# A change to a kernel

A Trainium2 kernel in raw Bass. Each change is traced through the code before it is run; then its result is given, and at the end why.

## The inputs

From the reference program:

~~~python
kernel_name = 'mk_flamingo_gated_d1_seqx_r8_f135c0'
~~~

The reference program's inputs, by name, type and shape:

~~~text
x: float32 [4, 256, 256]
ctx_1024: float32 [4, 256, 128]
g_xattn: float32 [1]
g_ffn: float32 [1]
L0_xattn_in_proj_w: float32 [256, 128]
L0_xattn_conv_w: float32 [256, 4]
L0_xattn_conv_b: float32 [256]
L0_xattn_x_proj_w: float32 [40, 256]
L0_xattn_dt_proj_w: float32 [256, 8]
L0_xattn_dt_proj_b: float32 [256]
L0_xattn_A_log: float32 [256, 16]
L0_xattn_D: float32 [256]
L0_ffn_w_gate: float32 [256, 1024]
L0_ffn_w_up: float32 [256, 1024]
L0_ffn_w_down: float32 [1024, 256]
~~~

## The kernel

This version passes the check below. Parts that the changes do not touch are left out, as marked.

~~~python
from contextlib import ExitStack
import concourse.bass as bass
from concourse import mybir
B, L, D_CTX, D_IN, NS, DR, TAPS, HID = 4, 256, 128, 256, 16, 8, 4, 1024
P = 128
C = D_IN // P
ES = P // NS
GROUPS = D_IN // ES
UNITS = GROUPS // 2
QUADS = 4
SETS = GROUPS // C // QUADS
KB = D_IN // P
IC = HID // (4 * P)
EPS = 1e-5
N_DECAY = 6
N_STATE = 4
N_PROD = 6
SPREAD_AHEAD = 4
T, A, V, G, S = "tensor", "scalar", "vector", "gpsimd", "sync"
ALL = (T, A, V, G, S)
FRONT = ("context", "conv", "gate_in", "b_wide", "c_wide", "step_low", "step", "softplus", "delta", "halves")
def order():
    steps = [(ALL, s) for s in (
        [("load",), ("masks",), ("taps",), ("project",), ("context", 0)] + [("conv", 0, q) for q in range(4)]
        + [("gate_in", 0), ("step_low", 0), ("step", 0), ("b_wide", 0), ("c_wide", 0), ("tables",), ("softplus", 0), ("delta", 0),
           ("halves", 0, 0), ("halves", 0, 1), ("context", 1), ("ahead",)])]
    front = {n: [] for n in range(B * UNITS)}
    behind = {n: [] for n in range(B * UNITS)}
    def put(n, engines, *step):
        (front if step[0] in FRONT else behind)[n].append((engines, step))
    for b in range(B):
        first = UNITS * b
        n = first - UNITS
        if b >= 1:
            if b >= 2:
                put(n - 1, ALL, "context", b)
            for q in range(4):
                put(n + q, (T,), "conv", b, q)
            put(n + 4, (A,), "gate_in", b)
            put(n + 5, (T,), "b_wide", b)
            put(n + 5, (A,), "b_wide", b)
# ... lines 42 to 49 left out
            put(n + 11, (A, V, S), "halves", b, 1)
        if b == 0:
            for i in range(4):
                put(6 + 2 * i, (A, G), "split_up", i)
        n = first + UNITS
        put(first + 11, (V, G), "finish", b, 0)
        if b == B - 1:
# ... lines 57 to 64 left out
        gate = n + (7 if quick else 8)
        for i in range(4):
            put(gate + i // (1 + quick), (T, A), "gate", b, i)
        up = gate + (2 if quick else 4)
# ... lines 69 to 78 left out
            put(k + 3, (V,), "wins", b, c, 0)
            put(k + 3, (V,), "wins", b, c, 1)
        if quick:
            put(n + 15, (T,), "down", b, 0)
            continue
        for i in range(3):
            put(n + 22 + i, (T,), "down", b, i)
# ... lines 86 to 90 left out
        steps.append((ALL, ("unit", n // UNITS, n % UNITS)))
        steps += front[n] + behind[n]
    last = B - 1
    steps += [((T,), ("flush",)), ((V, G), ("finish", last, 1)), ((T,), ("down", last - 1, 1)), ((T, V, S), ("down", last - 1, 2)),
              ((T, V, G), ("residual", last))]
    steps += [((T,), ("down", last - 1, k)) for k in range(3, 6)]
    steps += [(ALL, s) for s in (
        [("norm", last), ("normed", last)]
        + [("gate", last, i) for i in range(4)] + [("up", last, i) for i in range(2)] + [("compare", last, 0)]
        + [("up", last, i) for i in range(2, 4)]
        + [("wins", last, 0, 0), ("wins", last, 0, 1), ("compare", last, 1)]
        + [("wins", last, 1, 0), ("wins", last, 1, 1)])]
    steps += [((V, S), ("down", last - 1, 5))] + [(ALL, ("down", last, k)) for k in range(6)]
    return steps
def banks(steps):
    used, at, turn = [[], [], []], {}, 0
    for engines, s in steps:
        kind = s[0]
        if T not in engines:
            continue
        if kind in ("b_wide", "c_wide", "step_low") and s[1] == 0:
            keys, bank = [s], 1 if kind == "step_low" else 0
        elif kind in ("context", "b_wide", "c_wide", "step_low", "step") or (kind == "conv" and s[2] == 0):
            keys, bank = [s[:2] if kind == "conv" else s], 2
        elif kind == "project":
            keys, bank = [("project", i) for i in range(3)], 2
        elif kind in ("residual", "normed"):
            keys, bank = [s], 0
        elif kind in ("gate", "up", "wins"):
            keys, bank = [s], None
        elif kind == "taps":
            keys, bank = [("taps", i) for i in range(2)], None
        elif kind == "down" and s[2] % 3 == 0:
            keys, bank = [("down", s[1], s[2] // 3)], 2 if s[1] in (B - 3, B - 2) else 1 + s[2] // 3
        else:
            continue
        for key in keys:
            n = bank
            if n is None:
                n, turn = turn, 1 - turn
            at[key] = (n, len(used[n]), used[n][-1] if used[n] else None)
            used[n].append(key)
    return at
def group(k, half):
    within = k % (UNITS // C)
    quad = 2 * (within % 2) + half
    return quad * SETS + within // 2, quad
def gated_block(nc, x, ctx_in, g_mix, g_ffn, in_w, conv_w, conv_b, xproj_w, step_w, step_b, a_log, skip,
                w_gate, w_up, w_down, out):
    F32, BF16, F32R = mybir.dt.float32, mybir.dt.bfloat16, mybir.dt.float32r
    ALU, ACT = mybir.AluOpType, mybir.ActivationFunctionType
    STEPS = order()
    BANK = banks(STEPS)
    with ExitStack() as stack:
        def sb(name, shape, dt=F32):
            return stack.enter_context(nc.sbuf_tensor(name, shape, dt))
        def sem(name):
            return stack.enter_context(nc.semaphore(name))
# ... lines 149 to 157 left out
        a_log_sb = sb("a_log_sb", [GROUPS, P])
        gains_sb = sb("gains_sb", [P, 2])
        up_raw = sb("up_raw", [P, KB, 2, HID])
        down_sb = sb("down_sb", [P, IC, 4, D_IN])
        ident = sb("ident", [P, P])
        plus_b = sb("plus_b", [P, P], BF16)
        minus_b = sb("minus_b", [P, P], BF16)
        spread_r = sb("spread_r", [P, ES, P], F32R)
        gather = sb("gather", [P, SETS, 32])
        power = sb("power", [P, C])
        in_taps = sb("in_taps", [P, TAPS, D_IN])
        xproj_t = sb("xproj_t", [P, C, DR + 2 * NS])
        b_wide = sb("b_wide", [P, C, P])
        c_wide = sb("c_wide", [P, C, P])
# ... lines 172 to 175 left out
        up_hi = sb("up_hi", [P, KB, 2, 4, D_IN], F32R)
        up_lo = sb("up_lo", [P, KB, 2, 4, D_IN], F32R)
# ... lines 178 to 186 left out
        low = sb("low", [DR, 2, L])
# ... lines 188 to 195 left out
        delta = sb("delta", [P, C, L])
        du = sb("du", [P, C, L])
        delta_h = sb("delta_h", [P, 2, 2, C, L], F32R)
        du_h = sb("du_h", [P, 2, 2, C, L], F32R)
# ... lines 200 to 211 left out
        gate_s = up_raw[:, 0].rearrange("p w (j t) -> p w j t", j=4)
# ... lines 213 to 219 left out
        dec_ps = [stack.enter_context(nc.psum_tensor(f"dec_ps{i}", [P, 2, L], F32)) for i in range(2)]
        drv_ps = [stack.enter_context(nc.psum_tensor(f"drv_ps{i}", [P, 2, L], F32)) for i in range(2)]
        y_ps = stack.enter_context(nc.psum_tensor("y_ps", [P, C, L], F32))
        work = [stack.enter_context(nc.psum_tensor(f"work{i}", [P, 2, L], F32)) for i in range(3)]
        ctx_loaded = [sem(f"ctx_loaded{b}") for b in range(B)]
        x_loaded = [sem(f"x_loaded{b}") for b in range(B)]
        taps_loaded, proj_loaded, small_loaded = sem("taps_loaded"), sem("proj_loaded"), sem("small_loaded")
        up_loaded, down_loaded = sem("up_loaded"), sem("down_loaded")
        stored = [sem(f"stored{i}") for i in range(4)]
        blank, masks_ready, pads_ready = sem("blank"), sem("masks_ready"), sem("pads_ready")
        masks_cast, diags_ready, taps_ready = sem("masks_cast"), sem("diags_ready"), sem("taps_ready")
        project_ready, a_raw, a_ready, gains_ready = sem("project_ready"), sem("a_raw"), sem("a_ready"), sem("gains_ready")
        hi_ready, lo_ready = sem("hi_ready"), sem("lo_ready")
        filled = [sem(f"filled{i}") for i in range(3)]
        ctx_turned = sem("ctx_turned")
        x_stats, x_moments, x_veps, x_rstd, x_shift = (sem(n) for n in ("x_stats", "x_moments", "x_veps", "x_rstd", "x_shift"))
        u_ready, z_ready, b_ready, c_ready, low_ready = (sem(n) for n in ("u_ready", "z_ready", "b_ready", "c_ready", "low_ready"))
# ... lines 237 to 239 left out
        delta_hi, delta_lo, du_hi, du_lo = (sem(n) for n in ("delta_hi", "delta_lo", "du_hi", "du_lo"))
        delta_moved, du_moved = sem("delta_moved"), sem("du_moved")
# ... lines 242 to 246 left out
        xnt_hi_ready, xnt_lo_ready, gate_out, gate_ready, h_ready, h_abs_ready = (
            sem(n) for n in ("xnt_hi_ready", "xnt_lo_ready", "gate_out", "gate_ready", "h_ready", "h_abs_ready"))
# ... lines 249 to 251 left out
        def steps_of(engine):
            return [step for engines, step in STEPS if engine in engines]
        def has(eng, key):
            n, before, _ = BANK[key]
            eng.wait_ge(filled[n], before + 1)
            return work[n]
        def last_read(key):
            kind, b = key[0], key[1]
            if kind == "wins":
                return kept_ready, 8 * b + 4 * key[2] + 2 * key[3] + 2
            return {
                "taps": lambda: (taps_ready, b + 1), "project": lambda: (project_ready, b + 1),
                "context": lambda: (ctx_turned, b + 1), "conv": lambda: (u_ready, b + 1),
                "b_wide": lambda: (b_ready, b + 1), "c_wide": lambda: (c_ready, b + 1), "step_low": lambda: (low_ready, b + 1),
                "step": lambda: (pos_ready, b + 1), "residual": lambda: (x2_ready, C * (b + 1)),
                "normed": lambda: (xnt_lo_ready, b + 1), "gate": lambda: (gate_out, 4 * b + key[2] + 1),
                "up": lambda: (h_ready, 4 * b + key[2] + 1), "down": lambda: (result_ready, 2 * b + key[2] + 1),
            }[kind]()
        def index(b, k):
            return UNITS * b + k
        @block.sync
        def _(sp):
            sp.dma_start(in_w_sb[:], in_w.rearrange("(c p) d -> p c d", p=P)).then_inc(taps_loaded, 16)
            sp.dma_start(conv_w_sb[:], conv_w.rearrange("(c p) k -> p c k", p=P)).then_inc(taps_loaded, 16)
            sp.dma_start(ctx_sb[:, 0], ctx_in[0].rearrange("(c p) d -> p c d", p=P)).then_inc(ctx_loaded[0], 16)
            sp.dma_start(xproj_sb[:], xproj_w).then_inc(proj_loaded, 16)
            sp.dma_start(step_w_sb[:], step_w.rearrange("(c p) r -> p c r", p=P)).then_inc(proj_loaded, 16)
            sp.dma_start(a_log_sb[:], a_log.rearrange("(g e) n -> g (e n)", e=ES)).then_inc(proj_loaded, 16)
            for dst, src in ((conv_b_sb, conv_b), (step_b_sb, step_b), (skip_sb, skip)):
                sp.dma_start(dst[:], src.rearrange("(c p) -> p c", p=P), allow_slow_non_contiguous=True).then_inc(small_loaded, 16)
            sp.dma_start(gains_sb[:, 0:1], g_mix[None, :].broadcast_to([P, 1])).then_inc(small_loaded, 16)
            sp.dma_start(gains_sb[:, 1:2], g_ffn[None, :].broadcast_to([P, 1])).then_inc(small_loaded, 16)
            sp.dma_start(x_sb[:, 0], x[0].rearrange("(c p) d -> p c d", p=P)).then_inc(x_loaded[0], 16)
            for b in range(1, B):
                sp.dma_start(ctx_sb[:, b], ctx_in[b].rearrange("(c p) d -> p c d", p=P)).then_inc(ctx_loaded[b], 16)
                sp.dma_start(x_sb[:, b], x[b].rearrange("(c p) d -> p c d", p=P)).then_inc(x_loaded[b], 16)
            sp.dma_start(up_raw[:, :, 0], w_gate.rearrange("(k p) i -> p k i", p=P)).then_inc(up_loaded, 16)
            sp.dma_start(up_raw[:, :, 1], w_up.rearrange("(k p) i -> p k i", p=P)).then_inc(up_loaded, 16)
            sp.dma_start(down_sb[:], w_down.rearrange("(c p j) n -> p c j n", p=P, j=4)).then_inc(down_loaded, 16)
            for step in steps_of(S):
                if step[0] == "halves":
# ... lines 293 to 296 left out
                    if b >= 2:
                        sp.wait_ge(used, UNITS * (b - 1))
                    for part, ready in ((0, hi), (1, lo)):
                        sp.wait_ge(ready, b + 1)
                        for q in range(2):
                            to = 64 * (q ^ part)
                            sp.dma_start(dst[to:to + 64, b % 2, q].bitcast(F32),
                                         parts[64 * q:64 * q + 64, part].bitcast(F32)).then_inc(done, 16)
                elif step[0] == "down" and step[2] % 3 == 2:
                    b, tt = step[1], step[2] // 3
                    sp.wait_ge(result_ready, 2 * b + tt + 1)
                    sp.dma_start(out[b, tt * P:(tt + 1) * P], result[:, b % 2, tt]).then_inc(stored[2 * (b % 2) + tt], 16)
            for i in range(4):
                sp.wait_ge(stored[i], 16 * B // 2)
        @block.gpsimd
        def _(pool):
            for step in steps_of(G):
                kind, b = step[0], step[1] if len(step) > 1 else None
                if kind == "masks":
                    pool.memset(ident[:], 0.0).then_inc(blank, 1)
                    pool.memset(ctx_t[:, :, 0:TAPS - 1], 0.0).then_inc(pads_ready, 1)
                    pool.memset(spread_f[:], 0.0).then_inc(blank, 1)
                    pool.memset(gather[:], 1.0).then_inc(blank, 1)
                    pool.memset(power[:], -0.5).then_inc(pads_ready, 1)
                    pool.memset(decay[:, :, :, 0:1], 0.0).then_inc(zero_col, 1)
                    pool.wait_ge(blank, 3)
                    pool.affine_select(out=ident[:], in_=ident[:], compare_op=ALU.not_equal, fill=1.0, base=0,
                                       pattern=[[-1, P]], channel_multiplier=1).then_inc(masks_ready, 1)
                    wide = spread_f[:].rearrange("p g (e n) -> p g e n", n=NS)
                    for rows, base in ((0, 0), (1, -64)):
                        pool.affine_select(out=wide, in_=wide, compare_op=ALU.not_equal, fill=1.0, base=base,
                                           pattern=[[-ES, ES], [-1, ES], [0, NS]],
                                           channel_multiplier=1).then_inc(masks_ready, 1)
                        pool.wait_ge(masks_ready, 2 + rows)
                    pool.affine_select(out=gather[:], in_=gather[:], compare_op=ALU.is_ge, fill=0.0, base=0,
                                       pattern=[[P, SETS], [-NS, 32]], channel_multiplier=1).then_inc(masks_ready, 1)
                    pool.wait_ge(masks_ready, 4)
                    pool.affine_select(out=gather[:], in_=gather[:], compare_op=ALU.is_ge, fill=0.0, base=NS - 1,
                                       pattern=[[-P, SETS], [NS, 32]], channel_multiplier=-1).then_inc(masks_ready, 1)
                elif kind == "context":
                    pool.wait_ge(pads_ready, 2)
                    pool.wait_ge(x_veps, b + 1)
                    pool.tensor_tensor(rstd[:, b], veps[:, b], power[:], ALU.pow).then_inc(x_rstd, 1)
                elif kind == "split_up":
                    k, w = divmod(step[1], 2)
                    pool.wait_ge(hi_ready, step[1] + 1)
                    pool.tensor_tensor(up_lo[:, k, w], up_raw[:, k, w].rearrange("p (g j) -> p j g", j=4),
                                       up_hi[:, k, w].bitcast(F32), ALU.subtract).then_inc(lo_ready, 1)
                elif kind == "softplus":
                    pool.wait_ge(pos_ready, b + 1)
                    if b:
                        pool.wait_ge(back_ready, b + 1)
                        pool.tensor_tensor(sp_lost[:], sp_exp[:], sp_back[:], ALU.subtract).then_inc(lost_ready, 1)
                    pool.wait_ge(lost_ready, b + 1)
                    pool.tensor_tensor(sp_abs[:], sp_pos[:], sp_lost[:], ALU.add).then_inc(sum_ready, 1)
                elif kind == "delta" and b:
                    pool.wait_ge(ln_ready, b + 1)
                    pool.wait_ge(sum_ready, b + 1)
                    pool.wait_ge(delta_hi, b)
                    pool.wait_ge(delta_lo, b)
                    pool.tensor_tensor(delta[:], sp_abs[:], sp_ln[:], ALU.add).then_inc(delta_ready, 1)
                    pool.wait_ge(delta_ready, b + 1)
                    if b:
                        pool.wait_ge(du_hi, b)
                        pool.wait_ge(du_lo, b)
                    pool.tensor_tensor(du[:], delta[:], u[:, b % 2], ALU.mult).then_inc(du_ready, 1)
                elif kind == "unit":
                    n = index(*step[1:])
# ... lines 365 to 380 left out
        def _(act):
# ... lines 382 to 394 left out
            for step in steps_of(A):
# ... lines 396 to 411 left out
                elif kind == "context":
# ... lines 413 to 417 left out
                    act.activation(ctx_t[:, b % 2, TAPS - 1:], bank[:].rearrange("p a t -> p (a t)")[:, 0:L],
                                   ACT.Copy).then_inc(ctx_turned, 1)
                elif kind == "gate_in":
                    act.preload_act_table_set("silu_and_others")
# ... lines 422 to 437 left out
                elif kind in ("b_wide", "c_wide"):
                    bank = has(act, step)
                    i = 0 if kind == "b_wide" else 1
                    if b >= 2:
                        act.wait_ge((scanned, prod_ready)[i], UNITS * (b - 1))
                    act.activation(bc[:, b % 2, i], bank[:, 0], ACT.Copy).then_inc((b_ready, c_ready)[i], 1)
                elif kind == "step_low":
                    bank = has(act, step)
                    act.activation(low[:, b % 2], bank[0:DR, 0], ACT.Copy).then_inc(low_ready, 1)
                elif kind == "softplus":
                    bank = has(act, ("step", b))
                    if b:
# ... lines 450 to 462 left out
                elif kind == "halves":
                    src, parts, ready, done, moved = (
                        (delta, delta_parts, delta_ready, delta_hi, delta_moved), (du, du_parts, du_ready, du_hi, du_moved))[step[2]]
                    act.wait_ge(ready, b + 1)
                    if b:
                        act.wait_ge(moved, 64 * b)
                    act.activation(parts[:, 0], src[:], ACT.Copy).then_inc(done, 1)
                elif kind == "tables":
                    act.wait_ge(project_ready, 3)
                    act.activation(a_neg[:], a_exp[:], ACT.Exp).then_inc(a_raw, 1)
                    act.wait_ge(a_raw, 1)
                    act.activation(a_exp[:], a_neg[:], ACT.Copy, scale=-1.0).then_inc(a_raw, 1)
                    act.wait_ge(a_raw, 2)
                    act.activation(a_neg[:], a_exp[:], ACT.Copy).then_inc(a_ready, 1)
                    act.wait_ge(a_ready, 1)
                elif kind == "ahead":
# ... lines 479 to 484 left out
                elif kind == "split_up":
                    k, w = divmod(step[1], 2)
                    act.wait_ge(up_loaded, 32)
                    act.activation(up_hi[:, k, w], up_raw[:, k, w].rearrange("p (g j) -> p j g", j=4),
                                   ACT.Copy).then_inc(hi_ready, 1)
                elif kind == "normed":
                    bank = has(act, step)
                    if b:
                        has(act, ("up", b - 1, 3))
                    act.activation(xnt_hi[:], bank[:], ACT.Copy).then_inc(xnt_hi_ready, 1)
                elif kind == "gate":
                    i = step[2]
                    bank = has(act, step)
                    if b:
                        act.wait_ge(h_ready, 4 * (b - 1) + i + 1)
                    act.activation(gate_s[:, i // 2, 2 * (i % 2):2 * (i % 2) + 2], bank[:],
                                   ACT.Copy).then_inc(gate_out, 1)
                    if b == B - 1:
                        if i == 0:
                            act.preload_act_table_set("silu_and_others")
                        act.wait_ge(gate_out, 4 * b + i + 1)
                        act.activation(gate_s[:, i // 2, 2 * (i % 2):2 * (i % 2) + 2],
                                       gate_s[:, i // 2, 2 * (i % 2):2 * (i % 2) + 2], ACT.Silu).then_inc(gate_ready, 1)
                elif kind == "silu":
                    act.preload_act_table_set("silu_and_others")
                    for i in range(4):
                        act.wait_ge(gate_out, 4 * b + i + 1)
                        act.activation(gate_s[:, i // 2, 2 * (i % 2):2 * (i % 2) + 2],
                                       gate_s[:, i // 2, 2 * (i % 2):2 * (i % 2) + 2], ACT.Silu).then_inc(gate_ready, 1)
                    act.preload_act_table_set("natural_log_exp_and_others")
                elif kind == "compare":
# ... lines 516 to 521 left out
        def _(dve):
            for step in steps_of(V):
                kind, b = step[0], step[1] if len(step) > 1 else None
                if kind == "taps":
                    dve.wait_ge(taps_loaded, 32)
                    dve.wait_ge(masks_ready, 1)
                    for c in range(C):
                        for k in range(TAPS):
                            last = dve.tensor_scalar(taps_d[:, c, k], ident[:], conv_w_sb[:, c, k:k + 1], None, ALU.mult)
                        last.then_inc(diags_ready, 1)
                elif kind == "project":
                    bank = has(dve, ("project", 0))
                    W = DR + 2 * NS
# ... lines 535 to 538 left out
                    dve.tensor_copy(c_wide[:].rearrange("p c (e n) -> p c e n", n=NS),
                                    src[:, :, None, DR + NS:W].broadcast_to([P, C, ES, NS])).then_inc(project_ready, 1)
                    bank = has(dve, ("project", 1))
                    dve.tensor_copy(step_wt[:], bank[0:DR].rearrange("p a t -> p (a t)")[:, 0:D_IN]).then_inc(project_ready, 1)
                elif kind == "context":
                    dve.wait_ge(x_loaded[b], 16)
# ... lines 545 to 549 left out
                    dve.wait_ge(x_moments, C * (b + 1))
                    dve.tensor_scalar(veps[:, b], moments[:, b, :, 1], EPS, None, ALU.add).then_inc(x_veps, 1)
                    dve.wait_ge(x_rstd, b + 1)
                    dve.scalar_tensor_tensor(shift[:, b], moments[:, b, :, 0], -1.0, rstd[:, b], ALU.mult,
                                             ALU.mult).then_inc(x_shift, 1)
                elif kind == "softplus":
                    dve.wait_ge(exp_ready, b + 1)
                    dve.tensor_scalar(sp_back[:], sp_exp[:], 1.0, 1.0, ALU.add, ALU.subtract).then_inc(back_ready, 1)
                    dve.wait_ge(back_ready, b + 1)
                    if b == 0:
                        dve.tensor_tensor(sp_lost[:], sp_exp[:], sp_back[:], ALU.subtract).then_inc(lost_ready, 1)
                elif kind == "delta" and b == 0:
                    dve.wait_ge(ln_ready, b + 1)
                    dve.wait_ge(sum_ready, b + 1)
                    dve.tensor_tensor(delta[:], sp_abs[:], sp_ln[:], ALU.add).then_inc(delta_ready, 1)
                    dve.wait_ge(delta_ready, 1)
                    dve.tensor_tensor(du[:], delta[:], u[:, 0], ALU.mult).then_inc(du_ready, 1)
                elif kind == "halves":
                    src, parts, hi, done = ((delta, delta_parts, delta_hi, delta_lo), (du, du_parts, du_hi, du_lo))[step[2]]
                    dve.wait_ge(hi, b + 1)
                    dve.tensor_tensor(parts[:, 1], src[:], parts[:, 0].bitcast(F32), ALU.subtract).then_inc(done, 1)
                elif kind == "unit":
                    n = index(*step[1:])
                    dve.wait_ge(du_spread, n + 1)
# ... lines 574 to 585 left out
                elif kind == "finish":
                    c = step[2]
                    n = C * b + c
                    dve.wait_ge(summed, UNITS // 2 // C * (n + 1))
                    dve.wait_ge(u_ready, b + 1)
                    if b:
# ... lines 592 to 659 left out
        def _(pe):
            def take(key):
                n, _, prior = BANK[key]
                if prior:
                    pe.wait_ge(*last_read(prior))
                return work[n]
            def spread(n, src, dst, ready):
                b, k = divmod(n, UNITS)
                c = k // (UNITS // C)
                for half in range(2):
                    g, quad = group(k, half)
                    last = pe.matmul(dst[n % 2][:, half], spread_r[:, g % ES], src[:, b % 2, quad // 2, c],
                                     start=True, stop=True)
                last.then_inc(ready, 1)
            def spread_delta(n):
                if n % UNITS == 0:
                    pe.wait_ge(delta_moved, 64 * (n // UNITS + 1))
                if n >= 2:
                    pe.wait_ge(decay_ready, n - 1)
                spread(n, delta_h, dec_ps, delta_spread)
            def spread_du(n):
                if n % UNITS == 0:
                    pe.wait_ge(du_moved, 64 * (n // UNITS + 1))
                if n >= 2:
                    pe.wait_ge(scanned, n - 1)
                spread(n, du_h, drv_ps, du_spread)
            def sum_states(s):
                b, r = divmod(s, UNITS // 2)
                c, r = divmod(r, SETS)
                pe.wait_ge(prod_ready, 2 * s + 2)
                if r == 0 and s >= SETS:
                    pe.wait_ge(skip_added, C * b + c)
                for quad in range(QUADS):
                    n = 2 * s + quad // 2
                    last = pe.matmul(y_ps[32 * quad:32 * quad + 32, c], gather[:, r], prod[:, n % N_PROD, quad % 2],
                                     start=(r == 0), stop=(r == SETS - 1), tile_position=(0, 32 * quad))
                last.then_inc(summed, 1)
            for step in steps_of(T):
                kind, b = step[0], step[1] if len(step) > 1 else None
                if kind == "taps":
                    for i in range(2):
                        bank = take(("taps", i))
                        for k in range(2):
                            for c in range(C):
                                pe.wait_ge(diags_ready, c + 1)
                                last = pe.matmul(bank[:, k, c * P:(c + 1) * P], in_w_sb[:, c], taps_d[:, c, 2 * i + k],
                                                 start=True, stop=True)
                        last.then_inc(filled[BANK["taps", i][0]], 1)
                elif kind == "project":
                    pe.wait_ge(proj_loaded, 16 * 3)
                    bank = take(("project", 0))
                    W = DR + 2 * NS
                    for c in range(C):
                        last = pe.transpose(bank[:, c, 0:W], xproj_sb[:, c * P:(c + 1) * P], ident[0:W, 0:W])
                    last.then_inc(filled[2], 1)
                    bank = take(("project", 1))
                    for c in range(C):
                        last = pe.transpose(bank[0:DR, 0, c * P:(c + 1) * P], step_w_sb[:, c], ident[:])
                    last.then_inc(filled[2], 1)
                    bank = take(("project", 2))
                    pe.transpose(bank[:, 0, 0:GROUPS], a_log_sb[:], ident[0:GROUPS, 0:GROUPS]).then_inc(filled[2], 1)
                elif kind == "context":
                    pe.wait_ge(ctx_loaded[b], 16)
                    bank = take(step)
                    for c in range(C):
                        last = pe.transpose(bank[:, 0, c * P:(c + 1) * P], ctx_sb[:, b, c], ident[:])
                    last.then_inc(filled[2], 1)
                elif kind == "conv":
                    q = step[2]
                    c = q // 2
                    if q == 0:
                        take(("conv", b))
                        pe.wait_ge(ctx_turned, b + 1)
                        pe.wait_ge(pads_ready, 1)
                        if b == 0:
                            pe.wait_ge(taps_ready, 2)
# ... lines 736 to 739 left out
                    if q == 3:
                        last.then_inc(filled[BANK["conv", b][0]], 1)
                elif kind in ("b_wide", "c_wide"):
                    pe.wait_ge(u_ready, b + 1)
                    bank = take(step)
                    for c in range(C):
                        last = pe.matmul(bank[:, 0], (b_wide if kind == "b_wide" else c_wide)[:, c], u[:, b % 2, c],
                                         start=(c == 0), stop=(c == C - 1))
                    last.then_inc(filled[BANK[step][0]], 1)
                elif kind == "step_low":
                    pe.wait_ge(u_ready, b + 1)
# ... lines 751 to 753 left out
                    for c in range(C):
                        last = pe.matmul(bank[0:DR, 0], xproj_t[:, c, 0:DR], u[:, b % 2, c], start=(c == 0), stop=(c == C - 1))
                    last.then_inc(filled[BANK[step][0]], 1)
                elif kind == "step":
                    pe.wait_ge(low_ready, b + 1)
                    bank = take(step)
                    for c in range(C):
                        last = pe.matmul(bank[:, c], step_wt[:, c * P:(c + 1) * P], low[:, b % 2], start=True, stop=True)
                    last.then_inc(filled[2], 1)
                elif kind == "ahead":
                    pe.wait_ge(masks_cast, 3)
                    for n in range(SPREAD_AHEAD):
                        spread_delta(n)
                    spread_du(0)
                elif kind == "unit":
                    n = index(*step[1:])
                    if n + 1 < UNITS * B:
# ... lines 771 to 778 left out
                elif kind == "residual":
                    pe.wait_ge(mixed_ready, C * (b + 1))
                    bank = take(step)
                    for lt in range(C):
                        for c in range(C):
                            last = pe.transpose(bank[:, lt, c * P:(c + 1) * P], mixed[:, c, lt * P:(lt + 1) * P], ident[:])
                    last.then_inc(filled[BANK[step][0]], 1)
                elif kind == "normed":
                    pe.wait_ge(xn_ready, C * (b + 1))
                    bank = take(step)
                    for k in range(KB):
                        for lt in range(C):
                            last = pe.transpose(bank[:, k, lt * P:(lt + 1) * P], xn[:, lt, k * P:(k + 1) * P], ident[:])
                    last.then_inc(filled[BANK[step][0]], 1)
                elif kind in ("gate", "up"):
                    i, w = step[2], 0 if kind == "gate" else 1
# ... lines 795 to 836 left out
_INS = ['x', 'ctx_1024', 'g_xattn', 'g_ffn', 'L0_xattn_in_proj_w', 'L0_xattn_conv_w', 'L0_xattn_conv_b',
        'L0_xattn_x_proj_w', 'L0_xattn_dt_proj_w', 'L0_xattn_dt_proj_b', 'L0_xattn_A_log', 'L0_xattn_D',
        'L0_ffn_w_gate', 'L0_ffn_w_up', 'L0_ffn_w_down']
def kernel(**inputs):
# ... lines 841 to 845 left out
    for name in _INS:
        a = _np.ascontiguousarray(inputs[name])
        arrays[f"in_{name}_dram"] = a
        args.append(nc.dram_tensor(f"in_{name}_dram", a.shape, mybir.dt.from_np(a.dtype), kind="ExternalInput").ap())
    args.append(nc.dram_tensor("out_dram", (B, L, D_IN), mybir.dt.float32, kind="ExternalOutput").ap())
# ... lines 851 to 854 left out
~~~

## The check

Each version is built for the chip and then run in the instruction-level simulator with its race detector on. The run must end, and the outputs must be finite and agree with the reference within bounds. A version can fail by a data race, a semaphore race, a deadlock, NaN or inf, wrong values, a read of memory that it has not written, or a refusal by the build. The simulator fills memory that was never written with NaN and refuses most reads of bytes that still belong to an earlier tile.

## Change 1, to the kernel above

~~~diff
--- before.py
+++ after.py
@@ -15,15 +15,18 @@
 N_DECAY = 6
 N_STATE = 4
 N_PROD = 6
-SPREAD_AHEAD = 4
+WARM = 40
+SPREAD_AHEAD = 6
 T, A, V, G, S = "tensor", "scalar", "vector", "gpsimd", "sync"
 ALL = (T, A, V, G, S)
 FRONT = ("context", "conv", "gate_in", "b_wide", "c_wide", "step_low", "step", "softplus", "delta", "halves")
 def order():
-    steps = [(ALL, s) for s in (
-        [("load",), ("masks",), ("taps",), ("project",), ("context", 0)] + [("conv", 0, q) for q in range(4)]
-        + [("gate_in", 0), ("step_low", 0), ("step", 0), ("b_wide", 0), ("c_wide", 0), ("tables",), ("softplus", 0), ("delta", 0),
-           ("halves", 0, 0), ("halves", 0, 1), ("context", 1), ("ahead",)])]
+    steps = [(ALL, ("load",)), (ALL, ("masks",)), ((T, A), ("context", 0)), (ALL, ("taps",))]
+    steps += [((T,), ("conv", 0, q)) for q in range(4)]
+    steps += [((T, V), ("project",)), ((A,), ("gate_in", 0)), ((T, A, V), ("step_low", 0)), ((T, A), ("step", 0)),
+              (ALL, ("softplus", 0)), ((A,), ("project",)), ((A,), ("tables",)), ((T, A), ("b_wide", 0)),
+              (ALL, ("delta", 0)), (ALL, ("halves", 0, 0)), (ALL, ("halves", 0, 1)), ((T, A), ("c_wide", 0)),
+              (ALL, ("ahead",)), ((V, G), ("context", 0)), (ALL, ("context", 1))]
     front = {n: [] for n in range(B * UNITS)}
     behind = {n: [] for n in range(B * UNITS)}
     def put(n, engines, *step):
@@ -35,7 +38,7 @@
             if b >= 2:
                 put(n - 1, ALL, "context", b)
             for q in range(4):
-                put(n + q, (T,), "conv", b, q)
+                put(n + q + (b == 1), (T,), "conv", b, q)
             put(n + 4, (A,), "gate_in", b)
             put(n + 5, (T,), "b_wide", b)
             put(n + 5, (A,), "b_wide", b)
@@ -50,7 +53,7 @@
             put(n + 11, (A, V, S), "halves", b, 1)
         if b == 0:
             for i in range(4):
-                put(6 + 2 * i, (A, G), "split_up", i)
+                put(7 + 2 * i, (A, V, G), "split_up", i)
         n = first + UNITS
         put(first + 11, (V, G), "finish", b, 0)
         if b == B - 1:
@@ -79,7 +82,9 @@
             put(k + 3, (V,), "wins", b, c, 0)
             put(k + 3, (V,), "wins", b, c, 1)
         if quick:
-            put(n + 15, (T,), "down", b, 0)
+            put(n + 14, (T,), "down", b, 0)
+            put(n + 15, (T,), "down", b, 1)
+            put(n + 15, (T, V, S), "down", b, 2)
             continue
         for i in range(3):
             put(n + 22 + i, (T,), "down", b, i)
@@ -91,16 +96,17 @@
         steps.append((ALL, ("unit", n // UNITS, n % UNITS)))
         steps += front[n] + behind[n]
     last = B - 1
-    steps += [((T,), ("flush",)), ((V, G), ("finish", last, 1)), ((T,), ("down", last - 1, 1)), ((T, V, S), ("down", last - 1, 2)),
-              ((T, V, G), ("residual", last))]
-    steps += [((T,), ("down", last - 1, k)) for k in range(3, 6)]
-    steps += [(ALL, s) for s in (
-        [("norm", last), ("normed", last)]
-        + [("gate", last, i) for i in range(4)] + [("up", last, i) for i in range(2)] + [("compare", last, 0)]
-        + [("up", last, i) for i in range(2, 4)]
-        + [("wins", last, 0, 0), ("wins", last, 0, 1), ("compare", last, 1)]
-        + [("wins", last, 1, 0), ("wins", last, 1, 1)])]
-    steps += [((V, S), ("down", last - 1, 5))] + [(ALL, ("down", last, k)) for k in range(6)]
+    steps += [((T,), ("flush",)), ((T,), ("down", last - 1, 3)), ((V, G), ("finish", last, 1)),
+              ((T, V, G), ("residual", last)), ((T,), ("down", last - 1, 4)), ((T,), ("down", last - 1, 5)), (ALL, ("norm", last)),
+              (ALL, ("normed", last))]
+    for c in range(IC):
+        steps += [(ALL, ("gate", last, i)) for i in (2 * c, 2 * c + 1)] + [(ALL, ("up", last, i)) for i in (2 * c, 2 * c + 1)]
+        steps += [((A, V), ("compare", last, c))]
+        if c == 0:
+            steps += [((V, S), ("down", last - 1, 5))]
+    for c in range(IC):
+        steps += [(ALL, ("wins", last, c, 0)), (ALL, ("wins", last, c, 1))]
+    steps += [(ALL, ("down", last, k)) for k in range(6)]
     return steps
 def banks(steps):
     used, at, turn = [[], [], []], {}, 0
@@ -109,11 +115,11 @@
         if T not in engines:
             continue
         if kind in ("b_wide", "c_wide", "step_low") and s[1] == 0:
-            keys, bank = [s], 1 if kind == "step_low" else 0
+            keys, bank = [s], 0 if kind == "b_wide" else 1
         elif kind in ("context", "b_wide", "c_wide", "step_low", "step") or (kind == "conv" and s[2] == 0):
             keys, bank = [s[:2] if kind == "conv" else s], 2
         elif kind == "project":
-            keys, bank = [("project", i) for i in range(3)], 2
+            keys, bank = [("project", i) for i in range(3)], None
         elif kind in ("residual", "normed"):
             keys, bank = [s], 0
         elif kind in ("gate", "up", "wins"):
@@ -163,6 +169,7 @@
         plus_b = sb("plus_b", [P, P], BF16)
         minus_b = sb("minus_b", [P, P], BF16)
         spread_r = sb("spread_r", [P, ES, P], F32R)
+        warm = sb("warm", [P, P], BF16)
         gather = sb("gather", [P, SETS, 32])
         power = sb("power", [P, C])
         in_taps = sb("in_taps", [P, TAPS, D_IN])
@@ -226,7 +233,7 @@
         taps_loaded, proj_loaded, small_loaded = sem("taps_loaded"), sem("proj_loaded"), sem("small_loaded")
         up_loaded, down_loaded = sem("up_loaded"), sem("down_loaded")
         stored = [sem(f"stored{i}") for i in range(4)]
-        blank, masks_ready, pads_ready = sem("blank"), sem("masks_ready"), sem("pads_ready")
+        warm_ready, blank, masks_ready, pads_ready = sem("warm_ready"), sem("blank"), sem("masks_ready"), sem("pads_ready")
         masks_cast, diags_ready, taps_ready = sem("masks_cast"), sem("diags_ready"), sem("taps_ready")
         project_ready, a_raw, a_ready, gains_ready = sem("project_ready"), sem("a_raw"), sem("a_ready"), sem("gains_ready")
         hi_ready, lo_ready = sem("hi_ready"), sem("lo_ready")
@@ -264,7 +271,7 @@
                 "context": lambda: (ctx_turned, b + 1), "conv": lambda: (u_ready, b + 1),
                 "b_wide": lambda: (b_ready, b + 1), "c_wide": lambda: (c_ready, b + 1), "step_low": lambda: (low_ready, b + 1),
                 "step": lambda: (pos_ready, b + 1), "residual": lambda: (x2_ready, C * (b + 1)),
-                "normed": lambda: (xnt_lo_ready, b + 1), "gate": lambda: (gate_out, 4 * b + key[2] + 1),
+                "normed": lambda: (xnt_lo_ready, b + 1), "gate": lambda: (gate_ready if b == B - 1 else gate_out, 4 * b + key[2] + 1),
                 "up": lambda: (h_ready, 4 * b + key[2] + 1), "down": lambda: (result_ready, 2 * b + key[2] + 1),
             }[kind]()
         def index(b, k):
@@ -297,7 +304,7 @@
                     if b >= 2:
                         sp.wait_ge(used, UNITS * (b - 1))
                     for part, ready in ((0, hi), (1, lo)):
-                        sp.wait_ge(ready, b + 1)
+                        sp.wait_ge(ready, b + 2)
                         for q in range(2):
                             to = 64 * (q ^ part)
                             sp.dma_start(dst[to:to + 64, b % 2, q].bitcast(F32),
@@ -313,6 +320,7 @@
             for step in steps_of(G):
                 kind, b = step[0], step[1] if len(step) > 1 else None
                 if kind == "masks":
+                    pool.memset(warm[:], 0.0).then_inc(warm_ready, 1)
                     pool.memset(ident[:], 0.0).then_inc(blank, 1)
                     pool.memset(ctx_t[:, :, 0:TAPS - 1], 0.0).then_inc(pads_ready, 1)
                     pool.memset(spread_f[:], 0.0).then_inc(blank, 1)
@@ -339,6 +347,8 @@
                     pool.tensor_tensor(rstd[:, b], veps[:, b], power[:], ALU.pow).then_inc(x_rstd, 1)
                 elif kind == "split_up":
                     k, w = divmod(step[1], 2)
+                    if step[1] % 2:
+                        continue
                     pool.wait_ge(hi_ready, step[1] + 1)
                     pool.tensor_tensor(up_lo[:, k, w], up_raw[:, k, w].rearrange("p (g j) -> p j g", j=4),
                                        up_hi[:, k, w].bitcast(F32), ALU.subtract).then_inc(lo_ready, 1)
@@ -352,13 +362,12 @@
                 elif kind == "delta" and b:
                     pool.wait_ge(ln_ready, b + 1)
                     pool.wait_ge(sum_ready, b + 1)
-                    pool.wait_ge(delta_hi, b)
-                    pool.wait_ge(delta_lo, b)
+                    pool.wait_ge(delta_hi, b + 1)
+                    pool.wait_ge(delta_lo, b + 1)
                     pool.tensor_tensor(delta[:], sp_abs[:], sp_ln[:], ALU.add).then_inc(delta_ready, 1)
                     pool.wait_ge(delta_ready, b + 1)
-                    if b:
-                        pool.wait_ge(du_hi, b)
-                        pool.wait_ge(du_lo, b)
+                    pool.wait_ge(du_hi, b + 1)
+                    pool.wait_ge(du_lo, b + 1)
                     pool.tensor_tensor(du[:], delta[:], u[:, b % 2], ALU.mult).then_inc(du_ready, 1)
                 elif kind == "unit":
                     n = index(*step[1:])
@@ -442,8 +451,9 @@
                         act.wait_ge((scanned, prod_ready)[i], UNITS * (b - 1))
                     act.activation(bc[:, b % 2, i], bank[:, 0], ACT.Copy).then_inc((b_ready, c_ready)[i], 1)
                 elif kind == "step_low":
-                    bank = has(act, step)
-                    act.activation(low[:, b % 2], bank[0:DR, 0], ACT.Copy).then_inc(low_ready, 1)
+                    if b:
+                        bank = has(act, step)
+                        act.activation(low[:, b % 2], bank[0:DR, 0], ACT.Copy).then_inc(low_ready, 1)
                 elif kind == "softplus":
                     bank = has(act, ("step", b))
                     if b:
@@ -464,9 +474,15 @@
                     src, parts, ready, done, moved = (
                         (delta, delta_parts, delta_ready, delta_hi, delta_moved), (du, du_parts, du_ready, du_hi, du_moved))[step[2]]
                     act.wait_ge(ready, b + 1)
-                    if b:
-                        act.wait_ge(moved, 64 * b)
-                    act.activation(parts[:, 0], src[:], ACT.Copy).then_inc(done, 1)
+                    if b == 0:
+                        dst = (delta_h, du_h)[step[2]]
+                        for q in range(2):
+                            rows = slice(64 * q, 64 * q + 64)
+                            act.activation(dst[rows, 0, q], src[rows], ACT.Copy).then_inc(done, 1)
+                    else:
+                        if b >= 2:
+                            act.wait_ge(moved, 64 * (b - 1))
+                        act.activation(parts[:, 0], src[:], ACT.Copy).then_inc(done, 1)
                 elif kind == "tables":
                     act.wait_ge(project_ready, 3)
                     act.activation(a_neg[:], a_exp[:], ACT.Exp).then_inc(a_raw, 1)
@@ -487,6 +503,8 @@
                     act.wait_ge(up_loaded, 32)
                     act.activation(up_hi[:, k, w], up_raw[:, k, w].rearrange("p (g j) -> p j g", j=4),
                                    ACT.Copy).then_inc(hi_ready, 1)
+                elif kind == "norm":
+                    act.preload_act_table_set("silu_and_others")
                 elif kind == "normed":
                     bank = has(act, step)
                     if b:
@@ -497,14 +515,9 @@
                     bank = has(act, step)
                     if b:
                         act.wait_ge(h_ready, 4 * (b - 1) + i + 1)
+                    last = b == B - 1
                     act.activation(gate_s[:, i // 2, 2 * (i % 2):2 * (i % 2) + 2], bank[:],
-                                   ACT.Copy).then_inc(gate_out, 1)
-                    if b == B - 1:
-                        if i == 0:
-                            act.preload_act_table_set("silu_and_others")
-                        act.wait_ge(gate_out, 4 * b + i + 1)
-                        act.activation(gate_s[:, i // 2, 2 * (i % 2):2 * (i % 2) + 2],
-                                       gate_s[:, i // 2, 2 * (i % 2):2 * (i % 2) + 2], ACT.Silu).then_inc(gate_ready, 1)
+                                   ACT.Silu if last else ACT.Copy).then_inc(gate_ready if last else gate_out, 1)
                 elif kind == "silu":
                     act.preload_act_table_set("silu_and_others")
                     for i in range(4):
@@ -552,6 +565,14 @@
                     dve.wait_ge(x_rstd, b + 1)
                     dve.scalar_tensor_tensor(shift[:, b], moments[:, b, :, 0], -1.0, rstd[:, b], ALU.mult,
                                              ALU.mult).then_inc(x_shift, 1)
+                elif kind == "step_low":
+                    bank = has(dve, step)
+                    dve.tensor_copy(low[:, 0], bank[0:DR, 0]).then_inc(low_ready, 1)
+                elif kind == "split_up" and step[1] % 2:
+                    k, w = divmod(step[1], 2)
+                    dve.wait_ge(hi_ready, step[1] + 1)
+                    dve.tensor_tensor(up_lo[:, k, w], up_raw[:, k, w].rearrange("p (g j) -> p j g", j=4),
+                                      up_hi[:, k, w].bitcast(F32), ALU.subtract).then_inc(lo_ready, 1)
                 elif kind == "softplus":
                     dve.wait_ge(exp_ready, b + 1)
                     dve.tensor_scalar(sp_back[:], sp_exp[:], 1.0, 1.0, ALU.add, ALU.subtract).then_inc(back_ready, 1)
@@ -566,8 +587,16 @@
                     dve.tensor_tensor(du[:], delta[:], u[:, 0], ALU.mult).then_inc(du_ready, 1)
                 elif kind == "halves":
                     src, parts, hi, done = ((delta, delta_parts, delta_hi, delta_lo), (du, du_parts, du_hi, du_lo))[step[2]]
-                    dve.wait_ge(hi, b + 1)
-                    dve.tensor_tensor(parts[:, 1], src[:], parts[:, 0].bitcast(F32), ALU.subtract).then_inc(done, 1)
+                    if b == 0:
+                        dst = (delta_h, du_h)[step[2]]
+                        for q in range(2):
+                            dve.wait_ge(hi, q + 1)
+                            rows, other = slice(64 * q, 64 * q + 64), slice(64 - 64 * q, 128 - 64 * q)
+                            dve.tensor_tensor(dst[other, 0, q], src[rows], dst[rows, 0, q].bitcast(F32),
+                                              ALU.subtract).then_inc(done, 1)
+                    else:
+                        dve.wait_ge(hi, b + 2)
+                        dve.tensor_tensor(parts[:, 1], src[:], parts[:, 0].bitcast(F32), ALU.subtract).then_inc(done, 1)
                 elif kind == "unit":
                     n = index(*step[1:])
                     dve.wait_ge(du_spread, n + 1)
@@ -673,13 +702,21 @@
                 last.then_inc(ready, 1)
             def spread_delta(n):
                 if n % UNITS == 0:
-                    pe.wait_ge(delta_moved, 64 * (n // UNITS + 1))
+                    if n == 0:
+                        pe.wait_ge(delta_hi, 2)
+                        pe.wait_ge(delta_lo, 2)
+                    else:
+                        pe.wait_ge(delta_moved, 64 * (n // UNITS))
                 if n >= 2:
                     pe.wait_ge(decay_ready, n - 1)
                 spread(n, delta_h, dec_ps, delta_spread)
             def spread_du(n):
                 if n % UNITS == 0:
-                    pe.wait_ge(du_moved, 64 * (n // UNITS + 1))
+                    if n == 0:
+                        pe.wait_ge(du_hi, 2)
+                        pe.wait_ge(du_lo, 2)
+                    else:
+                        pe.wait_ge(du_moved, 64 * (n // UNITS))
                 if n >= 2:
                     pe.wait_ge(scanned, n - 1)
                 spread(n, du_h, drv_ps, du_spread)
@@ -696,7 +733,11 @@
                 last.then_inc(summed, 1)
             for step in steps_of(T):
                 kind, b = step[0], step[1] if len(step) > 1 else None
-                if kind == "taps":
+                if kind == "load":
+                    pe.wait_ge(warm_ready, 1)
+                    for _ in range(WARM):
+                        pe.matmul(work[0][:, 0, 0:P], warm[:], warm[:], start=True, stop=True)
+                elif kind == "taps":
                     for i in range(2):
                         bank = take(("taps", i))
                         for k in range(2):
@@ -711,15 +752,18 @@
                     W = DR + 2 * NS
                     for c in range(C):
                         last = pe.transpose(bank[:, c, 0:W], xproj_sb[:, c * P:(c + 1) * P], ident[0:W, 0:W])
-                    last.then_inc(filled[2], 1)
+                    last.then_inc(filled[BANK["project", 0][0]], 1)
                     bank = take(("project", 1))
                     for c in range(C):
                         last = pe.transpose(bank[0:DR, 0, c * P:(c + 1) * P], step_w_sb[:, c], ident[:])
-                    last.then_inc(filled[2], 1)
+                    last.then_inc(filled[BANK["project", 1][0]], 1)
                     bank = take(("project", 2))
-                    pe.transpose(bank[:, 0, 0:GROUPS], a_log_sb[:], ident[0:GROUPS, 0:GROUPS]).then_inc(filled[2], 1)
+                    pe.transpose(bank[:, 0, 0:GROUPS], a_log_sb[:], ident[0:GROUPS, 0:GROUPS]).then_inc(
+                        filled[BANK["project", 2][0]], 1)
                 elif kind == "context":
                     pe.wait_ge(ctx_loaded[b], 16)
+                    if b == 0:
+                        pe.wait_ge(masks_ready, 1)
                     bank = take(step)
                     for c in range(C):
                         last = pe.transpose(bank[:, 0, c * P:(c + 1) * P], ctx_sb[:, b, c], ident[:])
@@ -764,7 +808,8 @@
                     pe.wait_ge(masks_cast, 3)
                     for n in range(SPREAD_AHEAD):
                         spread_delta(n)
-                    spread_du(0)
+                        if n == 1:
+                            spread_du(0)
                 elif kind == "unit":
                     n = index(*step[1:])
                     if n + 1 < UNITS * B:
~~~

### Trace

1. The diff in order.
- Constants: `WARM = 40` added, `SPREAD_AHEAD` 4 to 6.
- `order()`: the prologue is reordered and given narrower engine lists. `conv` for b=1 moves one unit. `split_up` moves and gains V. `down` and the tail are reordered.
- `banks()`: `project` goes to alternating banks 0/1. For b=0, `b_wide` takes bank 0, and `c_wide` and `step_low` take bank 1.
- New buffer `warm` (bf16, 256 B per partition) and semaphore `warm_ready`.
- `last_read` for the last `gate` uses `gate_ready`.
- Sync `halves`: `ready` is awaited at b+2.
- Pool: memset of `warm`, odd `split_up` skipped, `delta` waits raised by one.
- ACT: `step_low` only for b>0. `halves` for b=0 writes `delta_h`/`du_h` directly. There is a preload at `norm` and a direct Silu for the last gate.
- DVE: `step_low`, odd `split_up` and `halves` for b=0.
- PE: new waits in `spread_delta`/`spread_du`, warm matmuls, `filled` indices for `project`, a mask wait for context 0, and `spread_du(0)` at n == 1.

2. Warm matmuls. `pool.memset(warm[:], 0.0).then_inc(warm_ready, 1)` comes first, and PE waits for 1. All 40 matmuls write `work[0][:, 0, 0:P]`, and `taps` 0 is the next writer there, also on PE. The Trainium skill's PSUM page says matmuls start and complete in program order. Nobody reads the bank between, and `filled[0]` is not incremented. Closed.

3. Bank sequence for the prologue.
- Bank 0: taps 0, project 0, project 2, b_wide 0.
- Bank 1: taps 1, project 1, step_low 0, c_wide 0.
- Bank 2: context 0, conv 0, step 0, context 1.

`filled` now follows `BANK`: project 0 brings `filled[0]` to 2, project 1 brings `filled[1]` to 2, project 2 brings `filled[0]` to 3. `context` and `step` still increment `filled[2]`, which is their bank.

4. Can `project_ready` be met by the wrong engine? `take(step_low 0)` waits for 2, meaning that DVE has read project 1. DVE gives two increments, and the third belongs to the other reader of project 2. On ACT, `project` now sits after `("softplus", 0)`, which needs `has(act, ("step", b))`, and PE issues `step` after passing step_low's wait. The third increment therefore cannot stand in for the second. b_wide 0 waits for 3, which needs softplus 0 on ACT. That needs step 0, issued before b_wide on PE. No cycle appears here.

5. Context 0 on V and G now follows `ahead`. Whether ACT's `gate_in` 0 needs `x_shift` is in left-out lines, so it is not settled here. Similarly, engine lists of later `step_low` steps are left out, and DVE's branch always writes `low[:, 0]`. Neither carries the verdict.

6. `ahead` with 6. PE issues delta 0, delta 1, du 0, then delta 2 to 5, where delta 5 waits `decay_ready` 4. `N_DECAY` is 6, so decays 0 to 5 fit the slots. ACT's part of `ahead` is left out.

7. `halves` 0 on ACT: q=0 writes `delta_h[0:64, 0, 0]`, q=1 writes `delta_h[64:128, 0, 1]`, and `delta_hi` reaches 2. On DVE, q=0 reads rows 0:64 of `delta` and `delta_h[0:64, 0, 0]` and writes `delta_h[64:128, 0, 0]`. q=1 reads rows 64:128 and writes rows 0:64. Both inputs start in one quadrant each time, and `delta_lo` reaches 2. These places equal the old DMA's `to = 64 * (q ^ part)`. PE's `spread_delta(0)` waits for hi 2 and lo 2. These three engines agree.

8. Counts for b=1: ACT brings `delta_hi` to 3 = b+2, matched by DVE's `dve.wait_ge(hi, b + 2)`. Pool at b=1 waits `delta_hi`, `delta_lo` at 2. PE at n=UNITS waits `delta_moved` at 64. That count assumes batch 1 provides the first 64.

9. Does Sync leave out b=0? The steps are `(ALL, ("halves", 0, 0)), (ALL, ("halves", 0, 1))`, and `ALL` contains S. The branch is still `if step[0] == "halves":`, with no test of b. The four left-out lines after it lie outside every hunk. In the passing code they must let b=0 through, because the old PE waited `delta_moved` at 64 for n=0 and Sync's four DMAs are the only printed source of it. So b=0 also issues the DMAs now.

10. Follow that DMA. For b=0, part 0, Sync waits `delta_hi` ≥ 2, which ACT reaches. It then copies `delta_parts[0:64, 0]` to `delta_h[0:64, 0, 0]`, and rows 64:128 to `delta_h[64:128, 0, 1]`. Part 1 waits `delta_lo` ≥ 2 and overwrites the other halves. The `du` step does the same.

11. What orders these writes against readers? DVE's q=1 subtract reads `delta_h[64:128, 0, 1]` after the same `delta_hi` of 2. Nothing puts it before or after the part-0 DMA. PE's `spread_delta(0)` reads `delta_h[:, 0, 0, 0]` after hi 2 and lo 2 and does not wait for `delta_moved`. The matmuls of all batch-0 units likewise have no order against the DMA writes. Each is a write and a read of the same SBUF bytes with no edge between.

12. What does the DMA carry? For b=0 the ACT and DVE branches no longer write `delta_parts` or `du_parts`; their first printed writers are at b=1. The source is therefore unwritten as far as the printed lines show. Moreover ACT at b=1 writes `parts[:, 0]` without a wait on `moved`, so it is also unordered with the batch-0 DMA's read.

13. Batch 1 is hit too. `delta_moved` reaches 64 from batch 0's stray DMAs, so PE's wait at n=UNITS can pass before batch 1's halves land in `delta_h[:, 1]`. That is a further unordered read.

14. Remaining places. The last gate writes Silu with `gate_ready`, and `last_read` follows it. `split_up` increments `lo_ready` from Pool (even) and DVE (odd). The waits on it are left out.

15. Weighing. The stray batch-0 DMAs are certain, since their waits are met. Their writes into `delta_h` and `du_h` conflict with DVE and PE reads on every schedule, and the read of the unwritten source is the second fault. With the race detector on, the unordered access is expected to be reported first. An unwritten read or NaN is the next likeliest report, and the unprinted `gate_in` dependence could give a hang instead.

Verdict before the run: it fails with a data race (chance of passing: 4 in 100).

### Result

The version failed with a data race.

~~~text
RaceCondition: Single-core race (core 0)
WRITE(delta_h) without proper synchronization with prior op READ(delta_h) which is DVE instruction #18, but this WRITE is only synchronized with DVE instructions through #16. The current op is SDMA packets on HWDGE queue of SP (qSPDynamicHW) engines 0,1,2,3,4,5,6,7,8,9,10,11,12,13,14,15 (#21 on engine 0).
Prior Instruction I-1072 : DVE TensorTensor wait:S[delta_hi]>=1 out=[dt.float32r@delta_h_set+131072:[[2048, 64], [1, 512]]] in=[dt.float32@delta_set:[[512, 64], [1, 512]], dt.float32@delta_h_set:[[2048, 64], [1, 512]]] op=AluOpType.subtract  update:S[delta_lo]++1
Current Instruction I-74 :  SP DMACopy wait:S[delta_hi]>=2 out=[dt.float32@delta_h_set:[[2048, 64], [1, 512]]] in=[dt.float32@delta_parts_set:[[1024, 64], [1, 512]]] queue=qSPDynamicHW mode=Copy oob_is_err=True cce_op=AluOpType.bypass single_packet=False ant_dge_precooked=False  update:S[delta_moved]+=16
~~~

## Trying a fix

Steps 9 to 11 found this fault. Current I-74 is Sync's first part-0 copy, started at `delta_hi` 2; prior I-1072 is DVE's q=0 subtract, started at `delta_hi` 1, not the q=1 one of step 11. S must leave both batch-0 `halves`, for `delta_h` and `du_h` alike.

~~~diff
--- before.py
+++ after.py
@@ -26,5 +26,5 @@
     steps += [((T, V), ("project",)), ((A,), ("gate_in", 0)), ((T, A, V), ("step_low", 0)), ((T, A), ("step", 0)),
               (ALL, ("softplus", 0)), ((A,), ("project",)), ((A,), ("tables",)), ((T, A), ("b_wide", 0)),
-              (ALL, ("delta", 0)), (ALL, ("halves", 0, 0)), (ALL, ("halves", 0, 1)), ((T, A), ("c_wide", 0)),
+              (ALL, ("delta", 0)), ((A, V), ("halves", 0, 0)), ((A, V), ("halves", 0, 1)), ((T, A), ("c_wide", 0)),
               (ALL, ("ahead",)), ((V, G), ("context", 0)), (ALL, ("context", 1))]
     front = {n: [] for n in range(B * UNITS)}
~~~

Without batch 0's copies only ACT and DVE fill slot 0, and PE waits for both. `delta_moved` and `du_moved` then reach 64 with batch 1, as the waits `64 * (n // UNITS)` and `64 * (b - 1)` assume; `b + 2` fits ACT's and DVE's counts. T and G have no printed `halves` branch. The main risk is a second fault in left-out lines, such as `gate_in` 0 or later `step_low` lists. Chance of passing: 82 in 100.

The patched version passed the check.

The run confirms that removing S from both batch-0 `halves` steps leaves no fault the simulator reports; the patched version was not run on a chip. The patch cures the fault, adds no order and gives up nothing of the change. The forecast's "only ACT and DVE fill slot 0" holds for batch 0 alone: Sync's batch-2 copies also write it, since `dst` is indexed by `b % 2`. The guessed left-out lines brought no second fault.

## Why change 1 failed

The rule, from the message: a write needs an ordering edge after an earlier read of the same bytes. Both increments that Sync's wait counts come from ACT, which does not wait for DVE's subtract before either of them, so the count says nothing about DVE's read.

Before the change DVE read `parts` instead, and PE waited for `delta_moved`, so the copies were ordered before every read of what they wrote.

A chip would be harmed (not run): on the printed lines the copies carry rows of `delta_parts` that batch 0 never writes, and they overwrite good halves.

The trace in hindsight. The verdict before the run was right, and steps 9 to 11 decided it. Step 11 named the q=1 subtract and the PE matmuls, while the detector reported the q=0 subtract first; the q=1 pair is also unordered on the printed lines. Step 9 rested partly on left-out lines, inferred from the old wait on `delta_moved`; the printed DMACopy confirms it. The second faults of steps 12 and 13, the unwritten source and the early count of 64, were not reported; the patched version has neither. Its pass settles, for the simulator, the doubts of steps 5, 6 and 14.

To carry over. When producers start writing a buffer directly in place of a staged DMA copy, check that the engine which issued the copy no longer issues it, by its engine list or by a test in its branch, and that the waits on the copy's completion counts were shifted to match. A copy that stays needs order against every read and write of the bytes that it writes.
